# A change to a kernel

A Trainium2 kernel in Tile. Each change is traced through the code before it is run; then its result is given, and at the end why.

## The inputs

The reference program's inputs, by name, type and shape:

~~~text
x: float32 [1, 48, 48, 768]
L0_conv_qkv_w: float32 [768, 2304]
L0_conv_qkv_b: float32 [2304]
L0_conv_proj_w: float32 [768, 768]
L0_conv_proj_b: float32 [768]
L0_conv_rel_pos_h: float32 [95, 64]
L0_conv_rel_pos_w: float32 [95, 64]
L0_conv_ln1_g: float32 [768]
L0_conv_ln1_b: float32 [768]
L0_conv_ln2_g: float32 [768]
L0_conv_ln2_b: float32 [768]
L0_conv_mlp_w1: float32 [768, 3072]
L0_conv_mlp_b1: float32 [3072]
L0_conv_mlp_w2: float32 [3072, 768]
L0_conv_mlp_b2: float32 [768]
L1_conv_w1: float32 [2, 8, 96, 96]
L1_conv_b1: float32 [2, 8, 96]
L1_conv_w2: float32 [2, 8, 96, 96]
L1_conv_b2: float32 [2, 8, 96]
~~~

## The kernel

This version passes the check below. Parts that the changes do not touch are left out, as marked.

~~~python
from contextlib import ExitStack
from functools import partial
import concourse.bass as bass
import concourse.tile as tile
from concourse import mybir
from concourse.bass import ds, ts
from concourse._compat import with_exitstack
F32 = mybir.dt.float32
F32R = mybir.dt.float32r
I32 = mybir.dt.int32
AF = mybir.ActivationFunctionType
ALU = mybir.AluOpType
AX = mybir.AxisListType
PSUM = bass.MemoryType.PSUM
DRAM = bass.MemoryType.DRAM
P = 128
HW = 48
T = HW * HW
NT = T // P
C = 768
NC = C // P
HD = 64
SG = 768
FF = 4 * C
FCH = 256
TB = 768
G = 384
NB = 8
BS = C // NB
CH = C // 2
KW = HW // 2 + 1
LAM = 0.01
LOW = -3.0e38
BIG = 1.0e15
V_LN1G, V_LN1B, V_LN2G, V_LN2B, V_QB, V_KB, V_VB, V_B1 = 0, 6, 12, 18, 24, 30, 36, 42
V_N = V_B1 + FF // P
# ... lines 37 to 62 left out
):
    nc = tc.nc
    def balanced_copy(i, dst, src):
        if i % 2:
            nc.scalar.copy(dst, src)
        else:
            nc.vector.tensor_copy(dst, src)
    const = ctx.enter_context(tc.tile_pool(name="const", bufs=1))
    ident = const.tile([P, P], F32, name="ident")
    nc.sync.dma_start(out=ident, in_=c_ident)
    vec = const.tile([P, V_N], F32, name="vec")
    nc.sync.dma_start(out=vec, in_=vecs)
    eps = const.tile([P, 1], F32, name="eps")
    nc.vector.memset(eps, 1e-5)
    ones = const.tile([P, P], F32, name="ones")
    nc.vector.memset(ones, 1.0)
    def col(i):
        return vec[:, i : i + 1]
    dram = ctx.enter_context(tc.tile_pool(name="scratch", bufs=1, space=DRAM))
    z1 = [dram.tile([HW * 2 * KW, CH], F32, name=f"z1_{k}") for k in range(2)]
    z2 = [dram.tile([HW * 2 * KW, CH], F32, name=f"z2_{k}") for k in range(2)]
    q_d = [dram.tile([P, T], F32, name=f"q_d{i}") for i in range(NC)]
    k_d = [dram.tile([P, T], F32, name=f"k_d{i}") for i in range(NC)]
    v_d = dram.tile([T, C], F32, name="v_d")
    oT = dram.tile([C, T], F32, name="oT")
    big1 = ctx.enter_context(tc.tile_pool(name="big1", bufs=1))
    main = big1.tile([P, NT * C], F32, name="main")
    x1 = main.rearrange("p (t c) -> p t c", t=NT)
    shared = big1.tile([P, NC * TB + 9 * G], F32, name="shared")
    xt = shared[:, : NC * TB].rearrange("p (c t) -> p c t", c=NC)
    xs = shared[:, NC * TB :].rearrange("p (k c t) -> p k c t", k=3, c=3)
    def normalise(pool, src, hat=None, made=None):
        stats = pool.tile([P, 2, 6], F32, name="stats")
        for i in range(2):
            nc.vector.bn_stats(stats[:, i, :], src[:, ts(i, C // 2)])
        mv = pool.tile([P, 2], F32, name="mv")
        nc.vector.bn_aggr(mv, stats.rearrange("p a b -> p (a b)"))
        rstd = pool.tile([P, 1], F32, name="rstd")
        nc.scalar.activation(rstd, mv[:, 1:2], AF.Sqrt, bias=eps)
        nc.vector.reciprocal(rstd, rstd)
        if hat is None:
            hat = pool.tile([P, C], F32, name="hat", bufs=4)
        last = nc.vector.tensor_scalar(hat, src, mv[:, 0:1], rstd, ALU.subtract, ALU.mult)
        if made is not None:
            made.append(last)
        return hat
    def transposed(psum, hats, dst, g, gcol, bcol, tag):
        for c in range(NC):
            tp = psum.tile([P, G], F32, name="tp", tag=tag)
            for i, hat in enumerate(hats):
                nc.tensor.transpose(tp[:, ts(i, P)], hat[:, ts(c, P)], ident)
            if c % 2:
                nc.scalar.activation(
                    dst[:, c, ts(g, G)], tp, AF.Identity, bias=col(bcol + c), scale=col(gcol + c)
                )
            else:
                nc.vector.tensor_scalar(
                    dst[:, c, ts(g, G)], tp, col(gcol + c), col(bcol + c), ALU.mult, ALU.add
                )
    def left(eng, a11, a12, a21, a22, s):
        eng.tensor_tensor(s[0], a21, a22, ALU.add)
        eng.tensor_tensor(s[1], s[0], a11, ALU.subtract)
        eng.tensor_tensor(s[2], a12, s[1], ALU.subtract)
        eng.tensor_tensor(a21, a11, a21, ALU.subtract)
    def right(eng, b11, b12, b21, b22, t):
        eng.tensor_tensor(t[0], b12, b11, ALU.subtract)
        eng.tensor_tensor(t[1], b22, t[0], ALU.subtract)
        eng.tensor_tensor(t[2], b21, t[1], ALU.subtract)
        eng.tensor_tensor(b12, b22, b12, ALU.subtract)
    def sums_of_tokens(xt, xs, piece=None):
        b11, b12, b21, b22 = (xt[:, ds(3 * i, 3), ts(j, G)] for i in range(2) for j in range(2))
        t1, t2, t4 = (xs[:, i] for i in range(3))
        steps = ((t1, b12, b11), (t2, b22, t1), (t4, b21, t2), (b12, b22, b12))
        for i, (dst, a, b) in enumerate(steps):
            if piece is None or piece == min(i, 2):
                nc.vector.tensor_tensor(dst, a, b, ALU.subtract)
    def parts_of_tokens(xt, xs, at=slice(None)):
        blocks = [xt[:, ds(3 * i, 3), ts(j, G)] for i, j in ((0, 0), (1, 0), (0, 1), (1, 1))]
        return [a[:, :, at] for a in (*blocks, *(xs[:, i] for i in range(3)))]
    blocks = x.rearrange("(a h b w) c -> a b h w c", h=8, b=3, w=16)
    def by_rows(a):
        return a.rearrange("p (h b w) -> p b h w", h=8, b=3, w=16)
    def by_blocks(a):
        return a.rearrange("p (b h w) -> p b h w", h=8, b=3, w=16)
    with ExitStack() as flag_scope:
        flag_pool = flag_scope.enter_context(tc.tile_pool(name="flag", bufs=1))
        sums = flag_pool.tile([P, NC * (T // G)], F32, name="sums")
        inverse = flag_pool.tile([P, G], F32, name="inverse")
        nc.vector.memset(inverse, 0.0)
        col_parts = flag_pool.tile([P, 2 * T], F32, name="col_parts")
        col_hi, col_lo = (col_parts[:, ts(i, T)].bitcast(F32R) for i in range(2))
        pw = col_parts.rearrange("p (c f) -> p c f", c=NC)
        with ExitStack() as att:
            cst = att.enter_context(tc.tile_pool(name="att_const", bufs=1))
            relT = cst.tile([P, 2, 2, 112], F32, name="relT")
            select = cst.tile([P, 2, P], F32R, name="select")
            r_pool = att.enter_context(tc.tile_pool(name="att_r", bufs=2))
            b_pool = att.enter_context(tc.tile_pool(name="att_b", bufs=3))
            banks = []
            def small_banks(psum, n):
                banks[:] = [psum.tile([P, G], F32, name=f"small{i}") for i in range(n)]
                for bank in banks:
                    nc.vector.memset(bank, 0.0)
            def small_bank():
                banks.append(banks.pop(0))
                return banks[-1]
            copies = [0]
            def two_parts(hi, lo, src):
                both = shared[:, ds(3 * T + (copies[0] % 2) * G, G)]
                copies[0] += 1
                dims = {f"x{i}": k for i, k in enumerate(src.shape[1:])}
                names = " ".join(dims)
                both = both.rearrange(f"p ({names}) -> p {names}", **dims)
                nc.scalar.copy(both, src)
                nc.scalar.copy(hi, src)
                nc.vector.tensor_tensor(lo, both, hi.bitcast(F32), ALU.subtract)
            heads = {}
            def fetch_values(pr):
                nc.sync.dma_start(
                    out=heads[pr][2], in_=v_d[:, ts(pr, P)].rearrange("(k p) f -> p k f", p=P)
                )
            def fetch(pr, pool=None):
                if pool is None:
                    three = [shared[:, ts(i, T)] for i in range(3)]
                else:
                    three = [pool.tile([P, T], F32, name=name) for name in ("qT", "kT", "v")]
                qT, kT, v = three
                nc.sync.dma_start(out=qT, in_=q_d[pr])
                nc.sync.dma_start(out=kT, in_=k_d[pr])
                heads[pr] = qT, kT, v.rearrange("p (k f) -> p k f", k=NT)
# ... lines 193 to 210 left out
            def relative(pr, c):
# ... lines 212 to 221 left out
                row_hi = r_pool.tile([P, G], F32R, name="row_hi")
                row_lo = r_pool.tile([P, G], F32R, name="row_lo")
                two_parts(row_hi, row_lo, hp)
                terms = b_pool.tile([P, 3, 3, G], F32R, name="terms")
# ... lines 226 to 239 left out
            def constants():
                nc.vector.memset(relT, 0.0)
                for j in range(2):
                    nc.sync.dma_start(out=relT[ts(j, 64), j], in_=rel)
                nc.vector.tensor_scalar(relT, relT, HD**0.5, None, ALU.mult)
                raw = shared[:, ds(3 * T + 2 * G, 2 * P)].rearrange("p (a k) -> p a k", a=2)
                for j in range(2):
                    nc.sync.dma_start(out=raw[ts(j, 64)], in_=c_select)
                nc.vector.tensor_copy(select, raw)
            def queries_keys_values(qkv):
                size = 0
                def view(*shape):
                    nonlocal size
                    n = 1
                    for k in shape:
                        n *= k
                    size += n
                    a = main[:, ds(size - n, n)]
                    if len(shape) == 2:
                        return a.rearrange("p (a b) -> p a b", b=shape[1])
                    return a.rearrange("p (a b c) -> p a b c", b=shape[1], c=shape[2])
                xt, xs = view(NC, TB), view(3, 3, G)
                pairs = [(view(NC, 2, P), view(3, 3, P)) for _ in range(2)]
                wpool = qkv.enter_context(tc.tile_pool(name="qkv_w", bufs=1))
                stage = qkv.enter_context(tc.tile_pool(name="qkv_out", bufs=7))
                upool = qkv.enter_context(tc.tile_pool(name="qkv_u", bufs=2))
                ln1 = qkv.enter_context(tc.tile_pool(name="ln1", bufs=3))
                psum = qkv.enter_context(tc.tile_pool(name="ps_qkv", bufs=1, space=PSUM))
                small_banks(qkv.enter_context(tc.tile_pool(name="ps_q", bufs=1, space=PSUM)), 2)
                wv = wpool.tile([P, NC, C], F32, name="wv")
                wvs = wpool.tile([P, 3, 3, CH], F32, name="wvs")
                def weights_of_values(k):
                    nc.sync.dma_start(
                        out=wv[:, :, ts(k, CH)],
                        in_=qkv_w[:, ds(2 * C + k * CH, CH)].rearrange("(c p) f -> p c f", p=P),
                    )
                    if k == 0:
                        return
                    left(
                        nc.gpsimd, wv[:, 0:3, :CH], wv[:, 3:6, :CH], wv[:, 0:3, CH:], wv[:, 3:6, CH:],
                        [wvs[:, i] for i in range(3)],
                    )
                def weights_of(pr, slot, behind=None):
                    w, ws = pairs[slot]
                    for i in range(2):
# ... lines 285 to 288 left out
                        if behind is not None:
                            tc.add_manual_dep(
# ... lines 291 to 302 left out
                def arrive(g):
                    x3 = b_pool.tile([P, 3, C], F32, name="x3", tag="terms")
                    for i in range(3):
                        nc.sync.dma_start(out=x3[:, i], in_=blocks[g, i])
                    arrived[g] = x3
                normalised = []
                def normal(t):
                    x3 = arrived[t // 3]
                    normalise(ln1, x3[:, t % 3], x3[:, t % 3], normalised)
                def channels_first(g):
                    x3 = arrived[g]
                    for c0 in range(0, NC, 2):
                        tp = [psum.tile([P, G], F32, name=f"m{c0 % 4 + j}") for j in range(2)]
# ... lines 316 to 328 left out
                def seven(product):
                    bank = [psum.tile([P, G], F32, name=f"m{i}") for i in range(4)]
                    def made(i, k, first):
                        product(bank[i], k, first)
                        return bank[i]
                    m1 = upool.tile([P, G], F32, name="m1")
                    nc.scalar.copy(m1, made(0, 1, True))
                    u = upool.tile([P, G], F32, name="u")
                    nc.vector.tensor_tensor(u, made(1, 6, True), m1, ALU.add)
                    u7 = upool.tile([P, G], F32, name="u7")
# ... lines 339 to 343 left out
                def queries_and_keys(p, pr, w, ws):
# ... lines 345 to 350 left out
                    }
                    def product(bank, k, first):
                        a, b = pairs_of[k]
                        for c in range(3):
                            nc.tensor.matmul(
                                bank, a[:, c, :], b[:, c, :], start=(first and c == 0),
                                stop=(c == 2), skip_group_check=not first,
                            )
                    for i, j, bank, other in seven(product):
                        bias = col((V_QB, V_KB)[i - 1] + pr)
                        o = stage.tile([P, G], F32, name="o")
# ... lines 362 to 368 left out
                def values(p, i):
# ... lines 370 to 377 left out
                    }
                    def product(bank, k, first):
                        a, b = pairs_of[k]
                        for c in range(3):
                            nc.tensor.matmul(
                                bank, a[:, c, :], b[:, c, :], start=(first and c == 0),
                                stop=(c == 2), skip_group_check=not first,
                            )
                    for k, j, bank, other in seven(product):
                        o = stage.tile([P, G], F32, name="o")
# ... lines 388 to 437 left out
            with tc.manual_schedule(engines={mybir.EngineType.PE, mybir.EngineType.SP}):
                with ExitStack() as qkv:
                    queries_keys_values(qkv)
                psum = att.enter_context(tc.tile_pool(name="ps_att", bufs=1, space=PSUM))
                small_banks(psum, 1)
                kv_b = att.enter_context(tc.tile_pool(name="att_kv_b", bufs=1))
                o_pool = att.enter_context(tc.tile_pool(name="att_o", bufs=2))
                kv = [None, kv_b]
                exps = main.rearrange("p (n j q) -> p n j q", n=18, j=2)
                RUN = 9
                def scores(pr, c, kt, p):
                    qT, kT = heads[pr][:2]
                    a, b = divmod(kt, 3)
                    sp = psum.tile([P, 2, 512], F32, name="sp", bufs=3)
# ... lines 452 to 464 left out
                def products(op, v, kt0, ps, first):
                    for i in range(first, first + 3):
                        for j in range(2):
                            nc.tensor.matmul(
                                op[ts(j, 64)], v[:, kt0 + i, ts(j, 64)], ps[i][:, j, :],
                                start=(kt0 + i == 0), stop=(kt0 + i == NT - 1),
                            )
                def set_aside(op):
                    ot = o_pool.tile([P, G], F32, name="ot")
                    nc.scalar.copy(ot, op)
                    return ot
                def finish(pr, c, acc, ot):
# ... lines 477 to 482 left out
                    rden = o_pool.tile([P, G], F32, name="rden", bufs=1)
# ... lines 484 to 490 left out
                    o = o_pool.tile([P, G], F32, name="o")
# ... lines 492 to 496 left out
                for n, (pr, c, u) in enumerate(runs):
# ... lines 498 to 503 left out
                    if u == 0:
                        acc = o_pool.tile([P, 2, G], F32, name="acc")
# ... lines 506 to 535 left out
                    if u == 0:
                        op = psum.tile([P, G], F32, name="op")
                    else:
                        done_acc = acc
                    waiting = (op, heads[pr][2], RUN * u, made)
                for i in (0, 3, 6):
                    products(*waiting, i)
                finish(*runs[-1][:2], acc, set_aside(waiting[0]))
        ln2 = flag_scope.enter_context(tc.tile_pool(name="ln2", bufs=4))
        for i in range(4):
            ln2.tile([P, C], F32, name="hat")
        pj = flag_scope.enter_context(tc.tile_pool(name="proj", bufs=6))
        def residual(t):
            nc.sync.dma_start(out=x1[:, t, :], in_=x[ts(t, P), :])
            nc.gpsimd.tensor_tensor(x1[:, t, :], x1[:, t, :], pb, ALU.add)
        def outputs(t, og=None):
            if og is None:
                og = pj.tile([P, NC, P], F32, name="og")
            nc.sync.dma_start(out=og, in_=oT[:, ts(t, P)].rearrange("(c p) t -> p c t", p=P))
            return og
        def projected(psum, t, og):
            for k in range(2):
                pp = psum.tile([P, CH], F32, name="pp", tag="o")
                for c in range(NC):
                    nc.tensor.matmul(
                        pp, og[:, c, :], pw[:, c, ts(k, CH)], start=(c == 0), stop=(c == NC - 1)
                    )
                half = x1[:, t, ts(k, CH)]
                nc.vector.tensor_tensor(half, pp, half, ALU.add)
        EARLY = NT // 2
        with tc.tile_pool(name="ps_flag", bufs=1, space=PSUM) as psum, tc.tile_pool(
            name="ps_early", bufs=2, space=PSUM
        ) as psum_early, tc.manual_schedule(engines={mybir.EngineType.PE}):
            early = {t: outputs(t) for t in range(3)}
            pb = pj.tile([P, C], F32, name="pb", bufs=1)
            nc.sync.dma_start(out=pb, in_=proj_b[0, :].partition_broadcast(P))
            b2 = pj.tile([P, C], F32, name="b2_early", bufs=1)
# ... lines 573 to 575 left out
            total = flag_pool.tile([P, 2], F32, name="total")
            nc.vector.tensor_reduce(total[:, 0:1], sums, AX.X, ALU.add)
            nc.vector.tensor_reduce(total[:, 1:2], inverse, AX.X, ALU.add)
            within = flag_pool.tile([P, 2], F32, name="within")
            nc.vector.tensor_scalar(within, total, BIG, None, ALU.is_lt)
            both = flag_pool.tile([P, 1], F32, name="both")
            nc.vector.tensor_tensor(both, within[:, 0:1], within[:, 1:2], ALU.mult)
            for t in range(1, EARLY):
                if t == 2:
                    line = psum.tile([1, P], F32, name="line")
                    nc.tensor.transpose(line, both, ident)
                    all_f = flag_pool.tile([1, 1], F32, name="all_f")
                    nc.vector.tensor_reduce(all_f, line, AX.X, ALU.min)
                    all_i = flag_pool.tile([1, 1], I32, name="all_i")
# ... lines 590 to 596 left out
        with tc.If(safe < 1):
            with ExitStack() as att:
                xnT = main.rearrange("p (c t) -> p c t", c=NC)
                with tc.tile_pool(name="g_ln1", bufs=3) as ln1, tc.tile_pool(
                    name="g_ps_ln1", bufs=2, space=PSUM
                ) as psum:
                    for g in range(T // G):
                        hats = []
                        for i in range(3):
                            xi = ln1.tile([P, C], F32, name="g_xt")
# ... lines 607 to 609 left out
                psum = att.enter_context(tc.tile_pool(name="ps_gen", bufs=2, space=PSUM))
                cst = att.enter_context(tc.tile_pool(name="gen_const", bufs=1))
                w_pool = att.enter_context(tc.tile_pool(name="gen_w", bufs=1))
                q_pool = att.enter_context(tc.tile_pool(name="gen_q", bufs=1))
                p_pool = att.enter_context(tc.tile_pool(name="gen_p", bufs=2))
                s_pool = att.enter_context(tc.tile_pool(name="gen_s", bufs=2))
                relT = cst.tile([HD, 2, 112], F32, name="g_relT")
                nc.sync.dma_start(out=relT, in_=rel)
                kb = cst.tile([P, NC], F32, name="g_kb")
# ... lines 619 to 622 left out
                for pr in range(NC):
                    w3 = []
                    for n, name in enumerate(("g_wq", "g_wk", "g_wv")):
                        w = w_pool.tile([P, NC, P], F32, name=name)
# ... lines 627 to 632 left out
                    vb = w_pool.tile([P, P], F32, name="g_vb")
                    nc.sync.dma_start(out=vb, in_=v_b[0, ts(pr, P)].partition_broadcast(P))
                    for g in range(T // G):
                        kp = psum.tile([P, G], F32, name="g_kp", tag="m")
# ... lines 637 to 649 left out
                    for g in range(T // G):
                        vp = psum.tile([P, 3, P], F32, name="g_vp", tag="m")
# ... lines 652 to 660 left out
                    for sg in range(T // SG):
                        q_aug = [
                            q_pool.tile([112, SG], F32, name=f"q_aug{j}", tag=f"q_aug{j}", bufs=2)
                            for j in range(2)
                        ]
                        for i in range(2):
                            qp = psum.tile([P, G], F32, name="qp", tag="m")
# ... lines 668 to 680 left out
                        for i in range(2):
                            hp = psum.tile([P, G], F32, name="g_hp", tag="m")
# ... lines 683 to 693 left out
                        rwT = q_pool.tile([P, SG], F32, name="rwT")
                        q_by_w = [q.rearrange("p (h w) -> p w h", w=HW) for q in q_aug]
                        rwT_by_w = rwT.rearrange("p (h w) -> p w h", w=HW)
                        for i in range(2):
                            wp = psum.tile([P, 24, 16], F32, name="g_wp", tag="m")
                            for r in range(24):
                                w = i * 24 + r
                                for j in range(2):
                                    nc.tensor.matmul(
                                        wp[ts(j, 64), r, :],
                                        relT[:, 1, 47 - w : 111 - w],
                                        q_by_w[j][0:64, w, :],
                                        start=True, stop=True,
                                    )
                            balanced_copy(i, rwT_by_w[:, ts(i, 24), :], wp)
                        rw = q_pool.tile([P, SG // P, P], F32, name="rw")
                        for i in range(2):
                            rp = psum.tile([P, 3, P], F32, name="g_rp", tag="m")
                            for k in range(3):
                                nc.tensor.transpose(rp[:, k, :], rwT[:, ts(3 * i + k, P)], ident)
                            balanced_copy(i, rw[:, ts(i, 3), :], rp)
                        for j in range(2):
                            for qt in range(SG // P):
                                s = p_pool.tile([P, T], F32, name="s")
                                mx = s_pool.tile([P, T // G], F32, name="mx")
# ... lines 719 to 721 left out
                                for g in range(T // G):
                                    sp = psum.tile([P, G], F32, name="g_sp", tag="s")
                                    nc.tensor.matmul(
                                        sp, q_aug[j][:, ts(qt, P)], k_aug[j][:, ts(g, G)],
                                        start=True, stop=True,
                                    )
                                    nc.vector.tensor_tensor_reduce(
                                        s[:, ts(g, G)].rearrange("p (a b) -> p a b", b=HW),
                                        sp.rearrange("p (a b) -> p a b", b=HW),
                                        by_col, 1.0, LOW, ALU.add, ALU.max, mx[:, g : g + 1],
                                    )
                                nmx = s_pool.tile([P, 1], F32, name="nmx")
                                nc.vector.tensor_reduce(nmx, mx, AX.X, ALU.max, negate=True)
                                den = s_pool.tile([P, 1], F32, name="g_den")
                                nc.scalar.activation(s, s, AF.Exp, bias=nmx, accum_out=den)
                                rden = s_pool.tile([P, 1], F32, name="rden")
                                nc.vector.reciprocal(rden, den)
                                diag = s_pool.tile([P, P], F32, name="diag")
                                nc.gpsimd.tensor_scalar(diag, ident, rden, None, ALU.mult)
                                op = psum.tile([P, P], F32, name="g_op", tag="o")
                                for kg in range(NT // 3):
                                    tp = psum.tile([P, 3, P], F32, name="tpp", tag="t")
                                    for i in range(3):
                                        nc.tensor.transpose(tp[:, i, :], s[:, ts(3 * kg + i, P)], ident)
                                    pT = s_pool.tile([P, 3, P], F32, name="pT", bufs=4)
                                    balanced_copy(kg, pT, tp)
                                    for i in range(3):
                                        kt = 3 * kg + i
# ... lines 750 to 753 left out
                                bp = psum.tile([P, P], F32, name="bp", tag="m")
                                nc.tensor.matmul(bp, ones, diag, start=True, stop=True)
                                rows = slice(64 * j, 64 * j + 64)
                                bc = s_pool.tile([P, P], F32, name="bc")
                                nc.scalar.copy(bc[rows, :], bp[rows, :])
                                ot = s_pool.tile([P, P], F32, name="ot_g")
                                nc.vector.tensor_tensor(ot[rows, :], op[rows, :], bc[rows, :], ALU.mult)
                                nc.sync.dma_start(
                                    out=oT[ds(pr * P + 64 * j, 64), ds(sg * SG + qt * P, P)],
                                    in_=ot[rows, :],
                                )
            with tc.tile_pool(name="g_ps_proj", bufs=2, space=PSUM) as psum:
# ... lines 766 to 771 left out
        with tc.tile_pool(name="ps_proj", bufs=2, space=PSUM) as psum:
            hats = []
            for t in range(EARLY, NT):
                projected(psum, t, later[t] if t in later else outputs(t))
                n = t - EARLY
                if n < 6:
                    hats.append(normalise(ln2, x1[:, n, :]))
                    nc.gpsimd.tensor_tensor(x1[:, n, :], x1[:, n, :], b2, ALU.add)
                if n in (2, 5):
                    transposed(psum, hats, xt, n // 3, V_LN2G, V_LN2B, tag="t")
                    hats = []
                if n == 5:
                    sums_of_tokens(xt, xs)
    turn = ctx.enter_context(tc.tile_pool(name="turn", bufs=6))
    first_loads = []
    def load_frequencies(half, k0):
        rows = z1[half].rearrange("(r k) c -> r k c", k=KW)
        tiles = []
        for k in range(k0, min(k0 + 4, KW), 2):
            n = min(2, KW - k)
            zi = turn.tile([P, C], F32, name="zi", tag="turn")
            zi = zi[: 2 * HW].rearrange("p (k c) -> p k c", c=CH)
            nc.sync.dma_start(out=zi[:, :n], in_=rows[:, k : k + n, :])
            tiles.append(zi)
        return tiles
    with ExitStack() as mlp:
        bias = mlp.enter_context(tc.tile_pool(name="mlp_const", bufs=1))
        b2 = bias.tile([P, C], F32, name="b2")
        nc.sync.dma_start(out=b2, in_=mlp_b2[0, :].partition_broadcast(P))
        rows_dft = bias.tile([P, 6, 2 * 2 * KW], F32, name="rows_dft")
        nc.sync.dma_start(out=rows_dft, in_=c_rows)
        psum = mlp.enter_context(tc.tile_pool(name="ps_mlp", bufs=1, space=PSUM))
        hpool = mlp.enter_context(tc.tile_pool(name="mlp_h", bufs=2))
        upool = mlp.enter_context(tc.tile_pool(name="mlp_u", bufs=2))
        wpool = mlp.enter_context(tc.tile_pool(name="mlp_w", bufs=2))
        n_f = FF // FCH
        kept = {}
        def hidden(p, n):
            w = wpool.tile([P, NC, FCH], F32, name="w1")
# ... lines 811 to 813 left out
            ws = wpool.tile([P, 3, 3, P], F32, name="w1s")
            a11, a12, a21, a22 = (w[:, ds(3 * j, 3), ts(i, P)] for i in range(2) for j in range(2))
            left(nc.gpsimd, a11, a12, a21, a22, [ws[:, i] for i in range(3)])
            v = wpool.tile([P, 2, C], F32, name="w2")
# ... lines 818 to 820 left out
            vs = wpool.tile([P, 3, CH], F32, name="w2s")
            right(
                nc.gpsimd, v[:, 0, :CH], v[:, 0, CH:], v[:, 1, :CH], v[:, 1, CH:],
                [vs[:, i] for i in range(3)],
            )
            h = hpool.tile([P, 2, TB], F32, name="hT")
            hs = hpool.tile([P, 3, G], F32, name="hs", bufs=1)
            kept[p, n] = h, hs, v, vs
            bank = [psum.tile([P, G], F32, name=f"h{i}") for i in range(4)]
            def product(i, a, b, start):
                for c in range(3):
                    nc.tensor.matmul(
                        bank[i], a[:, c, :], b[:, c, :],
                        start=(start and c == 0), stop=(c == 2), skip_group_check=not start,
                    )
            def gelu(i, k, src):
                nc.scalar.activation(
                    h[:, i, ts(k, G)], src, AF.Gelu, bias=col(V_B1 + 2 * n + i)
                )
            def summed(src, other, name, bufs=2):
                t = upool.tile([P, G], F32, name=name, bufs=bufs)
                nc.vector.tensor_tensor(t, src, other, ALU.add)
                return t
            b11, b21, t3, b22, t1, t2, t4 = parts_of_tokens(xt, xs)
            s1, s2, s4 = (ws[:, i] for i in range(3))
            product(0, a11, b11, True)
            m1 = upool.tile([P, G], F32, name="m1")
            nc.scalar.copy(m1, bank[0])
            product(1, s2, t2, True)
            u = summed(bank[1], m1, "u")
            yield
            product(2, a21, t3, True)
            u7 = summed(bank[2], u, "u7")
            product(3, s1, t1, True)
            gelu(1, 1, summed(bank[3], u7, "c", 3))
            yield
            product(0, a12, b21, False)
            gelu(0, 0, bank[0])
            product(2, a22, t4, False)
            gelu(1, 0, summed(bank[2], u, "c", 3))
            product(3, s4, b22, False)
            gelu(0, 1, summed(bank[3], u, "c", 3))
            left(
                nc.vector, h[:, 0, :G], h[:, 1, :G], h[:, 0, G:], h[:, 1, G:],
# ... lines 865 to 868 left out
        def added(p, n, i):
            h, hs, v, vs = kept[p, n]
            bank = [psum.tile([P, CH], F32, name=f"o{k}") for k in range(4)]
            if n == 0:
                acc[i] = upool.tile([P, CH], F32, name=f"acc{i}", bufs=1)
# ... lines 874 to 876 left out
            s1, s2, s4 = (hs[:, k, ts(i, P)] for k in range(3))
            b11, t3, b21, b22 = (v[:, f, ts(k, CH)] for f in range(2) for k in range(2))
            t1, t2, t4 = (vs[:, k] for k in range(3))
            t = 2 * (p * 3) + i
            x11, x12, x21, x22 = (
                x1[:, t + 3 * j, ts(k, CH)] for j in range(2) for k in range(2)
            )
            def product(k, a, b, start, *into):
                nc.tensor.matmul(bank[k], a, b, start=start, stop=True, skip_group_check=not start)
                for dst in into:
                    nc.vector.tensor_tensor(dst, bank[k], dst, ALU.add)
            nc.tensor.matmul(bank[0], a11, b11, start=True, stop=True)
            if n == 0:
                nc.vector.tensor_copy(acc[i], bank[0])
            else:
                nc.vector.tensor_tensor(acc[i], bank[0], acc[i], ALU.add)
            product(1, s2, t2, True, acc[i])
            product(2, s3, t3, True, x22)
            product(3, s1, t1, True, x22)
            product(0, a12, b21, False, x11)
            product(2, a22, t4, False, x21)
            product(3, s4, b22, False, x12)
            if n == n_f - 1:
                nc.vector.tensor_tensor(x21, x21, acc[i], ALU.add)
                nc.gpsimd.tensor_tensor(x12, x12, acc[i], ALU.add)
                nc.gpsimd.tensor_tensor(x22, x22, acc[i], ALU.add)
        def rows_forward(p):
            for k in range(2):
                for g in (2 * p, 2 * p + 1):
                    for a, parts in enumerate(((0,), (1, 2), (3, 4), (5,))):
                        zp = psum.tile([2 * 2 * KW, CH], F32, name="zp", tag=f"o{a}")
                        for b in parts:
                            nc.tensor.matmul(
                                zp, rows_dft[:, b, :], x1[:, 3 * g + b // 2, ts(k, CH)],
                                start=(b == parts[0]), stop=(b == parts[-1]),
                            )
                        zt = turn.tile([2 * 2 * KW, CH], F32, name="zt", bufs=8)
                        if p < 2:
                            nc.scalar.copy(zt, zp)
                        else:
                            balanced_copy(a, zt, zp)
                        nc.sync.dma_start(out=z1[k][ts(4 * g + a, 4 * KW), :], in_=zt)
                if (p, k) == (2, 0):
                    first_loads.extend(load_frequencies(0, k0) for k0 in (0, 4))
        hats = {}
        def normalised(p, i):
            t = 6 * p + i
            hats[i] = turn.tile([P, C], F32, name="hat2", tag="turn")
            normalise(upool, x1[:, t, :], hats[i])
            nc.gpsimd.tensor_tensor(x1[:, t, :], x1[:, t, :], b2, ALU.add)
        def turned(piece):
            for i in range(4 * piece, 4 * piece + 4):
                j, c = divmod(i, NC)
                tp = psum.tile([P, G], F32, name="tp2", tag=f"h{i % 4}")
                for k in range(3):
                    nc.tensor.transpose(tp[:, ts(k, P)], hats[3 * j + k][:, ts(c, P)], ident)
                nc.scalar.activation(
                    xt[:, c, ts(j, G)], tp, AF.Identity, bias=col(V_LN2B + c), scale=col(V_LN2G + c)
                )
        with tc.manual_schedule(engines={mybir.EngineType.PE}):
            for p in range(T // TB):
                for n in range(n_f):
# ... lines 939 to 952 left out
    with ExitStack() as sp:
        psum = sp.enter_context(tc.tile_pool(name="ps_spec", bufs=2, space=PSUM))
        cst = sp.enter_context(tc.tile_pool(name="spec_const", bufs=1))
        zin = sp.enter_context(tc.tile_pool(name="spec_in", bufs=2))
        mid = sp.enter_context(tc.tile_pool(name="spec_mid", bufs=2))
        size = 0
        def view(rows, *shape):
            nonlocal size
            n = 1
            for k in shape:
                n *= k
            size += n
            names = "abc"[: len(shape)]
            dims = dict(zip(names, shape))
            return shared[:rows, ds(size - n, n)].rearrange(
                f"p ({' '.join(names)}) -> p {' '.join(names)}", **dims
            )
# ... lines 970 to 972 left out
        a1n = view(BS, NB, BS)
        irows = view(4 * KW, 6, P)
        icols = view(2 * HW, 2 * HW)
        cols = view(2 * HW, 2 * HW)
        d1 = cst.tile([BS, 2, NB], F32, name="d1")
# ... lines 978 to 986 left out
        nc.sync.dma_start(out=icols, in_=c_icols)
        nc.sync.dma_start(out=irows, in_=c_irows)
        nc.vector.tensor_scalar(a1n, a1[:, 1], -1.0, None, ALU.mult)
        z2_h = [z.rearrange("(r k) c -> r k c", k=KW) for z in z2]
        NBH = NB // 2
        def by_k(a):
            return a.rearrange("p (k h) -> p k h", h=HW)
        class Unit:
            def __init__(self, half, k0):
                self.half, self.k0 = half, k0
                self.nk = min(4, KW - k0)
                self.n = self.nk * HW
                self.zz = []
            def load(self):
                self.zi = first_loads.pop(0) if first_loads else load_frequencies(self.half, self.k0)
            def columns(self, i):
                if i == 0:
                    self.xf = mid.tile([BS, NBH, 2, 4, HW], F32, name="xf")
                if i >= self.nk:
                    return
                fp = psum.tile([BS, NBH, 2, HW], F32, name="fp", tag="f")
                for b in range(NBH):
                    nc.tensor.matmul(
                        fp[:, b].rearrange("p t h -> p (t h)"), self.zi[i // 2][:, i % 2, ts(b, BS)], cols,
                        start=True, stop=True,
                    )
                balanced_copy(i, self.xf[:, :, :, i, :], fp)
            def first(self, i):
                if i == 0:
                    self.o1 = mid.tile([BS, NBH, 4, 3, HW], F32, name="o1")
                b = NBH * self.half + i
                re, im = (
                    self.xf[:, i, t, : self.nk, :].rearrange("p k h -> p (k h)") for t in range(2)
                )
                lp = psum.tile([BS, 2, 4 * HW], F32, name="lp", tag="l")
                for t, (wr, wi) in enumerate(
                    ((a1[:, 0, b], a1n[:, b]), (a1[:, 1, b], a1[:, 0, b]))
                ):
                    nc.tensor.matmul(lp[:, t, : self.n], wr, re, start=True, stop=False)
                    nc.tensor.matmul(lp[:, t, : self.n], wi, im, start=False, stop=True)
                nc.vector.tensor_scalar(
                    self.o1[:, i, : self.nk, 1], by_k(lp[:, 0, : self.n]), d1[:, 0, b : b + 1], 0.0,
                    ALU.add, ALU.max,
                )
                nc.scalar.activation(
                    self.o1[:, i, : self.nk, 2], by_k(lp[:, 1, : self.n]), AF.Relu,
                    bias=d1[:, 1, b : b + 1],
                )
                nc.gpsimd.tensor_scalar(
                    self.o1[:, i, : self.nk, 0], self.o1[:, i, : self.nk, 2], -1.0, None, ALU.mult
                )
            def second(self, i):
                if i >= self.nk:
                    return
                zz = mid.tile([2 * HW, NBH, BS], F32, name="zz", bufs=10)
                self.zz.append(zz)
                blocks_at = NBH * self.half
                mp = psum.tile([2 * HW, NBH, BS], F32, name="mp2", tag="m")
                for e in range(NBH):
                    for t in range(2):
# ... lines 1047 to 1049 left out
                        )
                nc.vector.tensor_tensor(zz, mp, d2[:, ds(blocks_at, NBH)], ALU.add)
                flat = zz.rearrange("p n o -> p (n o)")
                cl = mid.tile([2 * HW, CH], F32, name="cl", bufs=3)
                nc.vector.tensor_scalar(cl, flat, LAM, -LAM, ALU.min, ALU.max)
                nc.gpsimd.tensor_tensor(flat, flat, cl, ALU.subtract)
            def back(self, i):
# ... lines 1057 to 1059 left out
                if i % 2 == 0:
                    self.y = mid.tile([2 * HW, 2, CH], F32, name="y", bufs=3)
                yp = psum.tile([2 * HW, CH], F32, name="yp", tag="y")
                nc.tensor.matmul(
                    yp, icols, zz.rearrange("p n o -> p (n o)"), start=True, stop=True
                )
                balanced_copy(i, self.y[:, i % 2, :], yp)
                if i % 2 or i == self.nk - 1:
                    n = i % 2 + 1
                    nc.sync.dma_start(
                        out=z2_h[self.half][:, ds(self.k0 + i + 1 - n, n), :], in_=self.y[:, :n]
                    )
        def rows_back(half, g):
            zo = zin.tile([4 * KW, 4, CH], F32, name="zo", bufs=3)
            nc.sync.dma_start(
                out=zo, in_=z2[half][ts(g, 16 * KW), :].rearrange("(a p) c -> p a c", a=4)
            )
            yield
            for i in range(3):
                yt = mid.tile([P, CH], F32, name="yt", bufs=4)
                rp = psum.tile([P, CH], F32, name="rps", tag="f")
                for e in range(2):
                    nc.tensor.matmul(
                        rp, irows[:, 2 * i + e, :], zo[:, i + e, :], start=(e == 0), stop=(e == 1)
                    )
                nc.vector.tensor_tensor(yt, rp, x1[:, 3 * g + i, ts(half, CH)], ALU.add)
                nc.sync.dma_start(out=out[ts(3 * g + i, P), ts(half, CH)], in_=yt)
                yield
        units = [Unit(half, k0) for half in range(2) for k0 in range(0, KW, 4)]
        ends = [[rows_back(half, g) for g in range(T // G)] for half in range(2)]
        def pieces(gens):
            for gen in gens:
                yield from gen
        with tc.manual_schedule(engines={mybir.EngineType.PE}):
            first_half = pieces(ends[0])
            for r in range(len(units) + 3):
                if r < len(units):
                    units[r].load()
                for i in range(4):
                    for stage, lag in (("back", 3), ("second", 2), ("first", 1), ("columns", 0)):
                        if 0 <= r - lag < len(units):
                            getattr(units[r - lag], stage)(i)
                    if r > len(units) // 2 + 4:
                        next(first_half, None)
            for _ in first_half:
# ... lines 1105 to 1107 left out
def _constants():
    import numpy as np
    n = HW
    k = np.arange(n)
    ang = 2 * np.pi * ((k[:, None] * k[None, :]) % n) / n
    cos, sin = np.cos(ang) / np.sqrt(n), np.sin(ang) / np.sqrt(n)
    onehot = np.repeat(np.eye(n), n, axis=1)
    select = np.zeros((64, 2, 8, 16))
    for part in range(2):
        for upper in range(2):
            for h in range(8):
                select[16 * part + 8 * upper + h, upper, h, :] = 1.0
        for w in range(16):
            select[32 + 16 * part + w, :, :, w] = 1.0
    fr = np.stack([cos[:, :KW], -sin[:, :KW]], 1).reshape(n, 2 * KW)
    twice = np.full((KW, 1), 2.0)
    twice[[0, KW - 1]] = 1.0
    si = sin[:KW] * twice
    si[[0, KW - 1]] = 0.0
    ir = np.concatenate([cos[:KW] * twice, -si], 0)
    fwd = np.zeros((8 * n, 8 * 2 * KW))
    inv = np.zeros((8 * 2 * KW, 8 * n))
    for r in range(8):
        fwd[r * n : (r + 1) * n, r * 2 * KW : (r + 1) * 2 * KW] = fr
        inv[r * 2 * KW : (r + 1) * 2 * KW, r * n : (r + 1) * n] = ir
    rows = np.zeros((P, 6, 4 * KW))
    irows = np.zeros((4 * KW, 6, P))
    for b in range(6):
        t, a = b // 2, (b + 1) // 2
        rows[:, b] = fwd[t * P : (t + 1) * P, a * 4 * KW : (a + 1) * 4 * KW]
        irows[:, b] = inv[a * 4 * KW : (a + 1) * 4 * KW, t * P : (t + 1) * P]
    cols = np.zeros((n, 2, 2, n))
    cols[:, 0, 0], cols[:, 0, 1] = cos, -sin
    cols[:, 1, 0], cols[:, 1, 1] = sin, cos
    icols = np.zeros((2, n, n, 2))
    icols[0, :, :, 0], icols[1, :, :, 0] = cos, -sin
    icols[0, :, :, 1], icols[1, :, :, 1] = sin, cos
    made = {
        "c_ident": np.eye(P),
        "c_onehot": onehot,
        "c_select": select.reshape(64, 2, P),
        "c_rows": rows,
        "c_cols": cols.reshape(2 * n, 2 * n),
        "c_icols": icols.reshape(2 * n, 2 * n),
        "c_irows": irows,
    }
    return {name: np.ascontiguousarray(a, np.float32) for name, a in made.items()}
def _laid_out(x, given):
    import numpy as np
    w = {name: np.asarray(a) for name, a in given.items()}
    def columns(v):
        return v.reshape(-1, P).T
    vecs = np.concatenate(
        [
            columns(v)
# ... lines 1163 to 1172 left out
    )
    rel = np.zeros((HD, 2, 112), np.float32)
    for i, name in enumerate(("L0_conv_rel_pos_h", "L0_conv_rel_pos_w")):
        rel[:, i, : 2 * HW - 1] = w[name][::-1].T
    arrays = {
        "x": np.asarray(x).reshape(T, C),
        "qkv_w": w["L0_conv_qkv_w"],
        "proj_w": w["L0_conv_proj_w"],
# ... lines 1181 to 1189 left out
        "fw2": w["L1_conv_w2"].transpose(2, 1, 0, 3),
        "fb2": w["L1_conv_b2"].reshape(2, -1),
    }
    return {name: np.ascontiguousarray(a) for name, a in arrays.items()}
def kernel(x, **given):
    import concourse.bacc as _bacc
    import concourse.tile as _tile
    from concourse import mybir as _mybir
    from concourse.bass_utils import run_bass_kernel_spmd as _run
    nc = _bacc.Bacc("TRN2", target_bir_lowering=False, num_devices=1)
    arrays, args = {}, []
    for name, a in {**_laid_out(x, given), **_constants()}.items():
        arrays[f"in_{name}_dram"] = a
        args.append(
            nc.dram_tensor(
# ... lines 1205 to 1207 left out
    args.append(nc.dram_tensor("out_0_dram", (T, C), F32, kind="ExternalOutput").ap())
    with _tile.TileContext(nc) as tc:
        block_then_afno(tc, *args)
    r = _run(nc, [arrays], core_ids=[0])
    return r.results[0]["out_0_dram"].reshape(1, HW, HW, C)
~~~

## The check

Each version is built for the chip and then run in the instruction-level simulator with its race detector on. The run must end, and the outputs must be finite and agree with the reference within bounds. A version can fail by a data race, a semaphore race, a deadlock, NaN or inf, wrong values, a read of memory that it has not written, or a refusal by the build. The simulator fills memory that was never written with NaN and refuses most reads of bytes that still belong to an earlier tile. Tile gives a tile its slot at its first write; tiles of one tag take their slots in the order in which the code first writes them, while other ready work may be reordered; a deadlock over slots is found when the kernel is built.

## Change 1, to the kernel above

~~~diff
--- before.py
+++ after.py
@@ -903,19 +903,40 @@
         def rows_forward(p):
             for k in range(2):
                 for g in (2 * p, 2 * p + 1):
-                    for a, parts in enumerate(((0,), (1, 2), (3, 4), (5,))):
-                        zp = psum.tile([2 * 2 * KW, CH], F32, name="zp", tag=f"o{a}")
-                        for b in parts:
-                            nc.tensor.matmul(
-                                zp, rows_dft[:, b, :], x1[:, 3 * g + b // 2, ts(k, CH)],
-                                start=(b == parts[0]), stop=(b == parts[-1]),
+                    banks = "oh"[g % 2]
+                    zp = [
+                        psum.tile([2 * 2 * KW, CH], F32, name="zp", tag=f"{banks}{a}")
+                        for a in range(4)
+                    ]
+                    begun = {}
+                    for n, pair in enumerate(
+                        (((0, 0), (1, 1)), ((4, 2), (5, 3)), ((2, 1), (0, 0)), ((5, 3), (3, 2)))
+                    ):
+                        for j, (b, a) in enumerate(pair):
+                            at = ts(j, 64)
+                            made = nc.tensor.matmul(
+                                zp[a], rows_dft[at, b, :], x1[at, 3 * g + b // 2, ts(k, CH)],
+                                start=(n < 2), stop=(n >= 2),
                             )
-                        zt = turn.tile([2 * 2 * KW, CH], F32, name="zt", bufs=8)
-                        if p < 2:
-                            nc.scalar.copy(zt, zp)
-                        else:
-                            balanced_copy(a, zt, zp)
-                        nc.sync.dma_start(out=z1[k][ts(4 * g + a, 4 * KW), :], in_=zt)
+                            if n < 2:
+                                begun[a] = made
+                            else:
+                                tc.add_manual_dep(
+                                    made.ins, begun[a].ins.name,
+                                    mybir.DependencyInfo(
+                                        mybir.DependencyClass.Sync, mybir.DependencyReason.DATA
+                                    ),
+                                    reason="same bank",
+                                )
+                        if n < 2:
+                            continue
+                        for a in (2 * n - 4, 2 * n - 3):
+                            zt = turn.tile([2 * 2 * KW, CH], F32, name="zt", bufs=8)
+                            if p < 2:
+                                nc.scalar.copy(zt, zp[a])
+                            else:
+                                balanced_copy(a, zt, zp[a])
+                            nc.sync.dma_start(out=z1[k][ts(4 * g + a, 4 * KW), :], in_=zt)
                 if (p, k) == (2, 0):
                     first_loads.extend(load_frequencies(0, k0) for k0 in (0, 4))
         hats = {}
@@ -1075,14 +1096,24 @@
                 out=zo, in_=z2[half][ts(g, 16 * KW), :].rearrange("(a p) c -> p a c", a=4)
             )
             yield
-            for i in range(3):
+            rp = []
+            for a, pair in enumerate(
+                (((0, 0), (0, 1)), ((1, 0), (0, 1)), ((2, 0), (1, 1)), ((2, 0), (2, 1)))
+            ):
+                if a < 3:
+                    rp.append(psum.tile([P, CH], F32, name="rps", tag="fml"[a]))
+                for i, j in pair:
+                    shared_half = (i, j) in ((0, 1), (2, 0))
+                    nc.tensor.matmul(
+                        rp[i][ts(j, 64)], irows[:, a + i, ts(j, 64)], zo[:, a, :],
+                        start=(not shared_half or a % 2 == 0),
+                        stop=(not shared_half or a % 2 == 1), skip_group_check=shared_half,
+                    )
+                if a == 0:
+                    continue
+                i = a - 1
                 yt = mid.tile([P, CH], F32, name="yt", bufs=4)
-                rp = psum.tile([P, CH], F32, name="rps", tag="f")
-                for e in range(2):
-                    nc.tensor.matmul(
-                        rp, irows[:, 2 * i + e, :], zo[:, i + e, :], start=(e == 0), stop=(e == 1)
-                    )
-                nc.vector.tensor_tensor(yt, rp, x1[:, 3 * g + i, ts(half, CH)], ALU.add)
+                nc.vector.tensor_tensor(yt, rp[i], x1[:, 3 * g + i, ts(half, CH)], ALU.add)
                 nc.sync.dma_start(out=out[ts(3 * g + i, P), ts(half, CH)], in_=yt)
                 yield
         units = [Unit(half, k0) for half in range(2) for k0 in range(0, KW, 4)]
~~~

### Trace

1. The diff, hunk by hunk.
 - `rows_forward`: four PSUM tiles `zp[a]`, each [100, 384] F32, are requested per `g`, from tags `o0..o3` (even `g`) or `h0..h3` (odd `g`). Six full-height matmuls become eight of 64 rows, from `rows_dft[at, b, :]` and `x1[at, ...]`.
 - The same hunk adds `tc.add_manual_dep(made.ins, begun[a].ins.name, ... Sync ...)` and moves the copies to `zt` and the stores to `z1` behind `n == 2` and `n == 3`.
 - `rows_back`: one tile per `i` under tag `f` becomes a list `rp` under tags `f`, `m`, `l`. Matmuls write `rp[i][ts(j, 64)]` from `irows[:, a + i, ts(j, 64)]`. An accumulator can now stay open over a `yield`.

2. Do eight half-height products equal the old six? `_constants` gives `t, a = b // 2, (b + 1) // 2`, so b = 0..5 is (t,a) = (0,0), (0,1), (1,1), (1,2), (2,2), (2,3). A block `a` has 4·KW = 100 columns and serves two image rows, tokens 96a to 96a+95.
 - a=0 needs t0 rows 0–95: both halves of b0.
 - a=1 needs t0 rows 96–127 (upper half of b1) and t1 rows 0–63 (lower half of b2).
 - a=2 needs t1 rows 64–127 (upper half of b3) and t2 rows 0–31 (lower half of b4).
 - a=3 needs t2 rows 32–127: both halves of b5.
 The trips issue: n=0, b0 lower and b1 upper; n=1, b4 lower and b5 upper; n=2, b2 lower and b0 upper; n=3, b5 lower and b3 upper. That is exactly the needed set. The omitted halves (b1 lower, b2 upper, b3 lower, b4 upper) are zero in `fwd`.

3. Flags. `start=(n < 2)`: a0 and a1 start at n=0, a2 and a3 at n=1. Each has its second and last product at n=2 (a1, a0) or n=3 (a3, a2), with `stop=(n >= 2)`. Every tile therefore gets one start, then one addition. Both products write the same 100 partitions and 384 columns, so the second meets set bits and adds. The copies `for a in (2 * n - 4, 2 * n - 3)` are a = 0, 1 after n=2 and a = 2, 3 after n=3. Each follows the tile's second product. No unwritten partition is read, since the tile has 100 partitions and M is 100.

4. Two row tiles write one bank. Could they collide? The lower half starts at partition 0 and the upper at 64, so they are distinct row tiles. The Trainium skill's PSUM page says that different row tiles must not access the same bank at once, and that software must synchronise them. Within a pair the banks differ: n=0 is a0/a1, n=1 is a2/a3, n=2 is a1/a0, n=3 is a3/a2. Across pairs each bank sees a change of tile: a0 lower then upper, a1 upper then lower, a2 lower then upper, a3 upper then lower. All four second products get the manual dependency on `begun[a]`, of class `Sync`, so a wait on the first one's completion is asked for rather than mere queue order. That covers exactly the four hazardous pairs.

5. Could the dependency point the wrong way? The call gives an instruction, then a name. In trace order `begun[a]` exists before `made`, and `made` is the one that must wait. PE order is manual, so the named instruction always precedes. If the edge meant the reverse it would contradict the ordinary write order and close a cycle. The only other call is in `weights_of`, whose arguments are left out. An instruction recording the name of what it depends on is the natural reading, but the printed lines do not settle it.

6. Next reuse of a bank. For k=0, p=0: g=0 uses `o0..o3` and g=1 uses `h0..h3`; for k=1, g=0 takes `o` again. With bufs=1 a new `zp` on `o0` waits for the earlier `zt` copy, which itself followed both products. So the previous user's row tiles are finished by then.

7. Can the `h` tags deadlock? `hidden` keeps `bank` over its yields: `product(0, a11, b11, True)` before the first, `product(0, a12, b21, False)` after the second. If `rows_forward` ran between these, `zp` on `h0` would need a slot that is released only by a later PE instruction. The driver loop (lines 939 to 952) is left out, so its call position is unseen. `turned` already takes `h{i % 4}` in the same driver, and `rows_forward` needs finished `x1` rows, which suits a place after a completed `hidden`. Nothing printed puts it inside one. The PSUM total is unchanged: eight tags of one bank each, [100,384] against [128,384].

8. Operand legality. `rows_dft[64:128]` and `x1[64:128]` share start partition 64, a legal row position. Output starts at 0. In `rows_back` outputs start at 0 or 64, legal column positions with M=64, as `op[ts(j, 64)]` in `products` has.

9. `rows_back` arithmetic. Old: tile i used irows 2i with zo block i, and irows 2i+1 with block i+1. New index `a + i` gives 2i for a=i and 2i+1 for a=i+1. Needed by token ranges:
 - i0 lower (0–63): block 0 only; i0 upper (64–127): blocks 0 and 1.
 - i1 lower (128–191): block 1; i1 upper (192–255): block 2.
 - i2 lower (256–319): blocks 2 and 3; i2 upper (320–383): block 3.
 Issued: a=0, (0,0),(0,1); a=1, (1,0),(0,1); a=2, (2,0),(1,1); a=3, (2,0),(2,1). All match, and skipped products are zero.

10. Starts there: (0,1) starts at a=0 and adds at a=1; (2,0) starts at a=2 and adds at a=3; the other four have start and stop true. Could a start wipe a neighbour's bits? A clear reaches only the quadrants written: the lower half is quadrants 0–1, the upper 2–3. In `rp[2]`, (2,1) starts after (2,0) has ended, and in other quadrants anyway. Two column tiles in one bank are allowed to run together, and the row tile is the same for all (K=100). `i = a - 1` is read when complete: i0 after a=1, i1 after a=2, i2 after a=3.

11. Slots over yields. bufs=2 with tags f, l, m, y makes eight banks, and all shapes hold 384 words. `rp[1]` (`m`) is written at a=1 and finished at a=2, with a single `second` call between; `mp` takes the other `m` slot. `rp[2]` (`l`) spans a single `first` call; `lp` takes the other. `rp[0]` (`f`) opens and closes between the first two yields, with no `columns` inside. No slot therefore waits on a later PE instruction. The tail loop (1105 to 1107) is left out; drained in sequence, only one generator is open. The number of yields stays four, since a=0 uses `continue`.

12. The `zt` and `yt` order is unchanged: a = 0, 1, 2, 3 into `z1[k][ts(4 * g + a, 4 * KW), :]`, and i = 0, 1, 2 into `out`. Each copy or add waits on the PE instruction that ends its tile, and matmuls complete in program order.

13. Weighing. No arithmetic, flag or slot fault appears. The riskiest new access is the second row tile's addition into a bank still being written by the first; `mybir.DependencyClass.Sync` on `begun[a]` closes it for all four tiles. What remains is the unseen call place of `rows_forward` against open `h` banks, which would show as a deadlock, and the builder's treatment of the same-engine edge. The forecast is a pass.

Verdict before the run: it passes the check (chance of passing: 70 in 100).

### Result

The version failed with a data race.

~~~text
PsumBankConflict: PSUM bank conflict (core 0): PE WRITE(zp_36815) and the earlier PE WRITE(zp_36815) both use PSUM bank 5, partitions 0-31, and nothing orders them: the earlier instruction is PE instruction #6582 and engine PE is only synchronized with PE instructions through #6580. PSUM collision: two Tensor Engine matmuls from different row tiles (stationary operands at SBUF partitions 64 and 0, tiling mode 64x128) write the same PSUM bank quadrant (partitions 0-99 and 0-99) without ordering. The PE array runs different row tiles of one tiling mode concurrently; on trn2 this is NRT error 1004 (PSUM_COLLISION) at 4 or more fp32 columns per matmul and silently wrong sums at 1-2 columns.
Prior Instruction I-36819 :  PE Matmult out=[dt.float32@zp_36815_set:[[384, 100], [1, 384]]] in=[dt.float32@main_89_set+884736:[[13824, 64], [1, 384]], dt.float32@rows_dft_35276_set+38500:[[600, 64], [1, 100]]] start_tensor_calc=True stop_tensor_calc=False tile_size=(64, 128) tile_position=(64, 0) 
Current Instruction I-36822 :  PE Matmult out=[dt.float32@zp_36815_set:[[384, 100], [1, 384]]] in=[dt.float32@main_89_set+768:[[13824, 64], [1, 384]], dt.float32@rows_dft_35276_set+200:[[600, 64], [1, 100]]] start_tensor_calc=False stop_tensor_calc=True tile_size=(64, 128) tile_position=(0, 0) 
~~~

## Trying a fix

The message names both writers of one `zp`. I-36819 reads `rows_dft` at 38500 = 64·600 + 100: b1, upper half, pair n = 0. I-36822 reads offset 200: b2, lower half, n = 2. Both go to `zp[1]`, from row positions 64 and 0. PE is synchronised only through #6580, short of #6582, so the `Sync` edge on `begun[a]` produced no wait: Tile leaves two TensorE writes to one bank of one tile in queue order. Steps 4 and 13 rested on that edge. Feeding both halves into one `zp[a]` set the fault off, in all four tiles. Separate banks or a real wait would repair it. Giving the lower halves `o` and the upper halves `h` keeps the paired row tiles; VectorE then adds the second part. `rows_back` shares banks between column tiles only.

~~~diff
--- before.py
+++ after.py
@@ -904,10 +904,11 @@
             for k in range(2):
                 for g in (2 * p, 2 * p + 1):
-                    banks = "oh"[g % 2]
                     zp = [
-                        psum.tile([2 * 2 * KW, CH], F32, name="zp", tag=f"{banks}{a}")
-                        for a in range(4)
+                        [
+                            psum.tile([2 * 2 * KW, CH], F32, name="zp", tag=f"{banks}{a}")
+                            for a in range(4)
+                        ]
+                        for banks in "oh"
                     ]
-                    begun = {}
                     for n, pair in enumerate(
                         (((0, 0), (1, 1)), ((4, 2), (5, 3)), ((2, 1), (0, 0)), ((5, 3), (3, 2)))
@@ -915,18 +916,8 @@
                         for j, (b, a) in enumerate(pair):
                             at = ts(j, 64)
-                            made = nc.tensor.matmul(
-                                zp[a], rows_dft[at, b, :], x1[at, 3 * g + b // 2, ts(k, CH)],
-                                start=(n < 2), stop=(n >= 2),
+                            nc.tensor.matmul(
+                                zp[j][a], rows_dft[at, b, :], x1[at, 3 * g + b // 2, ts(k, CH)],
+                                start=True, stop=True,
                             )
-                            if n < 2:
-                                begun[a] = made
-                            else:
-                                tc.add_manual_dep(
-                                    made.ins, begun[a].ins.name,
-                                    mybir.DependencyInfo(
-                                        mybir.DependencyClass.Sync, mybir.DependencyReason.DATA
-                                    ),
-                                    reason="same bank",
-                                )
                         if n < 2:
                             continue
@@ -934,7 +925,8 @@
                             zt = turn.tile([2 * 2 * KW, CH], F32, name="zt", bufs=8)
                             if p < 2:
-                                nc.scalar.copy(zt, zp[a])
+                                nc.scalar.copy(zt, zp[0][a])
                             else:
-                                balanced_copy(a, zt, zp[a])
+                                balanced_copy(a, zt, zp[0][a])
+                            nc.vector.tensor_tensor(zt, zp[1][a], zt, ALU.add)
                             nc.sync.dma_start(out=z1[k][ts(4 * g + a, 4 * KW), :], in_=zt)
                 if (p, k) == (2, 0):
~~~

Each of the eight products now has its own bank, so no bank takes two row tiles before its reader has finished; reuse waits for that copy or addition. The eight tags are the same eight banks, and each addition has one PSUM input. The risk is `h` being taken already for even `g`, but the same call took `h` for odd `g` and built. A later fault in `rows_back` could still show; a pass is likelier. Chance of passing: 86 in 100.

The patched version passed the check.

The pass confirms that one bank per row tile removes the race, so the fault is cured and not merely hidden; the patched version was not run on a chip. It does not show why the `Sync` edge gave no wait. Given up in `rows_forward` are the accumulation in PSUM, replaced by a VectorE addition per tile, and the alternation of `o` and `h` between successive `g`. The new `rows_back` stays in place, though no run tested it alone.

## Why change 1 failed

The rule that decides the case is settled for Tile: two TensorE accesses to one bank of one PSUM tile, with no other engine's access to that bank traced between them, get no order beyond the queue's, which is not enough across row tiles of one tiling mode. The Trainium skill's PSUM page leaves that synchronisation to software. Before the change each product in `rows_forward` read all 128 rows, so one row tile alone wrote each `zp` and queue order sufficed.

A chip may be exposed too: for two row tiles that collide, that page measures a reported error, or silently wrong sums for very narrow outputs. Whether this pair, with two matmuls between, overlaps in time was not run.

The trace in hindsight. Step 4 went wrong. It found the hazard and all four pairs, then closed them with "so a wait on the first one's completion is asked for rather than mere queue order". That a requested edge becomes a semaphore wait was assumed. A safe form is one PSUM tile per row tile, which the patched version uses.

Step 5 asked about the call's direction but not whether any wait results. Step 13 named "the builder's treatment of the same-engine edge" as open, yet let `mybir.DependencyClass.Sync` close the hazard and forecast a pass.

Step 7's suspicion of a slot deadlock on the `h` tags was not borne out: such a deadlock is found when the kernel is built, and the failing version got as far as the simulator. The patched version takes the `h` tags for every `g` and passes.

To carry over. When a matmul is split into row tiles at different SBUF start partitions, check that no two row tiles of one tiling mode write one PSUM bank quadrant without a completion wait or an explicit drain between them. Do not count a same-engine manual dependency on PE as such a wait unless something shows that the wait is emitted.
